# A change to a kernel

A Trainium2 kernel in Tile for eight cores. Each change is traced through the code before it is run; then its result is given, and at the end why.

## The reference

~~~python
import numpy as np
import jax
import jax.numpy as jnp
def _softmax(x, axis=-1):
    return jax.nn.softmax(x, axis=axis)
def _gelu(x):
    return jax.nn.gelu(x, approximate=True)
def _silu(x):
    return jax.nn.silu(x)
def _sigmoid(x):
    return jax.nn.sigmoid(x)
def _layernorm(x, axis=-1, eps=1e-05):
    m = jnp.mean(x, axis=axis, keepdims=True)
    v = jnp.var(x, axis=axis, keepdims=True)
    return (x - m) / jnp.sqrt(v + eps)
def _scatter_add(tgt, idx, src, axis=0):
    return tgt.at[idx].add(src)
def _segment_sum(src, seg, n):
    return jax.ops.segment_sum(src, seg, n)
kernel_name = 'mk_cond_resid_d2_seqx_r2_6e4bb0'
def setup_float32(seed: int=0):
    np.random.seed(seed)
    _w = jnp.asarray
    def _rec_inputs():
        import jax
        import jax.numpy as jnp
        _rk = jax.random.key(0)
        x = -1.528e-05 + 0.9999 * jax.random.normal(jax.random.fold_in(_rk, 1), (128, 128, 512), jnp.float32)
        _lenS = 128 - jax.random.randint(jax.random.fold_in(_rk, 7), (128,), 0, max(1, 128 // 4) + 1, jnp.int32)
        _lenS2 = 128 - jax.random.randint(jax.random.fold_in(_rk, 8), (128,), 0, max(1, 128 // 4) + 1, jnp.int32)
        cond_1024 = -0.00608245 + 1.00131 * jax.random.normal(jax.random.fold_in(_rk, 11), (128, 512), jnp.float32)
        return (x, cond_1024)
    x, cond_1024 = _rec_inputs()
    def _L0_cond_setup():
        import jax, jax.numpy as jnp
        import numpy as np
        LATENT = 512
        key = jax.random.key(0)
        k1, k2, k3, k4 = jax.random.split(key, 4)
        B, T, D = (64, 256, LATENT)
        h_t = jax.random.normal(k1, (B, D), dtype=jnp.float32)
        z = jax.random.normal(k2, (B, T, D), dtype=jnp.float32)
        bound = 1.0 / np.sqrt(2 * D)
        W = jax.random.uniform(k3, (D, 2 * D), minval=-bound, maxval=bound, dtype=jnp.float32)
        b = jax.random.uniform(k4, (D,), minval=-bound, maxval=bound, dtype=jnp.float32)
        alpha = jnp.full((D,), 0.1, dtype=jnp.float32)
        return {'h_t': h_t, 'z': z, 'W': W, 'b': b, 'alpha': alpha}
    _L0_cond_all = _L0_cond_setup()
    _L0_cond_in = {k: v for k, v in _L0_cond_all.items() if k in ('W', 'b', 'alpha')}
    del _L0_cond_all
    def _L1_cond_setup():
        import jax, jax.numpy as jnp
        import numpy as np
        N, T, D, H = (64, 256, 512, 512)
        key = jax.random.key(0)
        k1, k2, k3, k4 = jax.random.split(key, 4)
        x = jax.random.normal(k1, (N, T, D), dtype=jnp.float32)
        h0 = jax.random.normal(k2, (N, H), dtype=jnp.float32)
        Wx = jax.random.normal(k3, (D, H), dtype=jnp.float32) / jnp.sqrt(jnp.float32(D))
        Wh = jax.random.normal(k4, (H, H), dtype=jnp.float32) / jnp.sqrt(jnp.float32(H))
        b = jnp.zeros((H,), dtype=jnp.float32)
        return {'x': x, 'h0': h0, 'Wx': Wx, 'Wh': Wh, 'b': b}
    _L1_cond_all = _L1_cond_setup()
    _L1_cond_in = {k: v for k, v in _L1_cond_all.items() if k in ('Wx', 'Wh', 'b')}
    del _L1_cond_all
    return {'x': x, 'cond_1024': cond_1024, 'L0_cond_W': _L0_cond_in['W'], 'L0_cond_b': _L0_cond_in['b'], 'L0_cond_alpha': _L0_cond_in['alpha'], 'L1_cond_Wx': _L1_cond_in['Wx'], 'L1_cond_Wh': _L1_cond_in['Wh'], 'L1_cond_b': _L1_cond_in['b']}
def reference_float32(x, cond_1024, L0_cond_W, L0_cond_b, L0_cond_alpha, L1_cond_Wx, L1_cond_Wh, L1_cond_b):
    import jax
    import jax.numpy as jnp
    def _L0_cond_ref(h_t, z, W, b, alpha):
        import jax, jax.numpy as jnp
        import numpy as np
        LATENT = 512
        D = h_t.shape[-1]
        Wh = W[:, :D]
        Wz = W[:, D:]
        leak = 1.0 - alpha
        def step(h, z_t):
            gate = jax.nn.sigmoid(h @ Wh.T + z_t @ Wz.T + b)
            h_new = jnp.tanh(h * leak + gate * z_t)
            return (h_new, h_new)
        _, hs = jax.lax.scan(step, h_t, jnp.swapaxes(z, 0, 1))
        return jnp.swapaxes(hs, 0, 1)
    def _L1_cond_ref(x, h0, Wx, Wh, b):
        import jax, jax.numpy as jnp
        import numpy as np
        N, T, D, H = (64, 256, 512, 512)
        xw = jnp.einsum('ntd,dh->nth', x, Wx) + b
        def step(prev_h, xw_t):
            next_h = jnp.tanh(xw_t + prev_h @ Wh)
            return (next_h, next_h)
        _, hs = jax.lax.scan(step, h0, jnp.swapaxes(xw, 0, 1))
        return jnp.swapaxes(hs, 0, 1)
    x = x + _L0_cond_ref(cond_1024, x, L0_cond_W, L0_cond_b, L0_cond_alpha)
    x = x + _L1_cond_ref(x, cond_1024, L1_cond_Wx, L1_cond_Wh, L1_cond_b)
    return x
_drawn_inputs = setup_float32
def setup_float32(seed=0):
    import zlib
    import numpy as np
    out = dict(_drawn_inputs(seed))
    spreads = {'L0_cond_alpha': (0.10000000149011612, 0.6), 'L1_cond_b': (0.0, 0.1)}
    factors = {'L0_cond_b': 26.719}
    for name, (base, spread) in spreads.items():
        noise = np.random.default_rng([zlib.crc32(name.encode()), seed]).standard_normal(out[name].shape)
        drawn = base * np.exp(spread * noise) if base else spread * noise
        out[name] = jnp.asarray(drawn.astype(out[name].dtype))
    for name, factor in factors.items():
        out[name] = (out[name] * factor).astype(out[name].dtype)
    return out
def setup_inputs():
    return {k: jnp.asarray(v).astype(jnp.bfloat16) for k, v in setup_float32(0).items()}
def reference(**inputs):
    out = reference_float32(**{k: v.astype(jnp.float32) for k, v in inputs.items()})
    return jax.tree.map(lambda v: v.astype(jnp.bfloat16), out)
~~~

## The kernel

This version passes the check below.

~~~python
from concourse import bass, mybir
F32 = mybir.dt.float32
BF = mybir.dt.bfloat16
ACTF = mybir.ActivationFunctionType
ALU = mybir.AluOpType
ENG = mybir.EngineType
T = 128
NB = 16
D = 512
B = 16
LAG = 5
def input_shard_spec():
    return {
        "x": (("core_a", "core_b", "hbm"), None, None),
        "cond_1024": (("core_a", "core_b", "hbm"), None),
    }
def kernel(tc, ins, outs):
    nc = tc.nc
    out = outs[0]
    x = ins["x"]
    pe, act, dve, pool, sp = nc.tensor, nc.scalar, nc.vector, nc.gpsimd, nc.sync
    from contextlib import ExitStack
    es = ExitStack()
    with es:
        cst = es.enter_context(tc.tile_pool(name="cst", bufs=1))
        recvp = es.enter_context(tc.tile_pool(name="recvp", bufs=1))
        ring = es.enter_context(tc.tile_pool(name="ring", bufs=1))
        psum = es.enter_context(tc.tile_pool(name="psum", bufs=1, space=bass.MemoryType.PSUM))
        ident = cst.tile([128, 128], BF, name="ident")
        wT = cst.tile([128, 8, 512], BF, name="wT")
        wx = cst.tile([128, 4, 512], BF, name="wx")
        wh = cst.tile([128, 4, 512], BF, name="wh")
        wnat = [cst.tile([128, 1024], BF, name=f"wnat{o}") for o in range(4)]
        zeros = cst.tile([128, 512], BF, name="zeros")
        condn = cst.tile([16, 512], BF, name="condn")
        small = cst.tile([12, 128], BF, name="small")
        cols = cst.tile([128, 12], F32, name="cols")
        leak = cst.tile([128, 4, 16], F32, name="leak")
        b1rep = cst.tile([128, 2, 4, 16], BF, name="b1rep")
        b0rep = cst.tile([128, 4, 8, 16], BF, name="b0rep")
        warm = cst.tile([128, 8], F32, name="warm")
        hinit = cst.tile([128, 4, 16], BF, name="hinit")
        GRP = ((0, 1), (1, 3), (3, 4))
        sg = [cst.tile([128, 16 * (b - a), 2], F32, name=f"sg{a}") for a, b in GRP]
        PIECES = [(8 * j, 8) for j in range(NB - 3)] + [(104, 4), (108, 4), (112, 4), (116, 4), (120, 4), (124, 2), (126, 2)]
        recv_b = [recvp.tile([128, 8, 512], BF, name=f"recv{j}") for j in range(NB)]
        recv = [recv_b[a // 8][16 * (a % 8):16 * (a % 8 + n)] for a, n in PIECES]
        def ptile(shape, dt, tag, bufs=1):
            return psum.tile(shape, dt, name=tag, tag=tag, bufs=bufs)
        def rtile(shape, dt, tag, bufs):
            return ring.tile(shape, dt, name=tag, tag=tag, bufs=bufs)
        u1 = ptile([128, 4, 8, 1, 16], F32, "u1")
        u2 = [ptile([128, 8, 2, 16], F32, f"u2{r}") for r in range(2)]
        u3 = ptile([128, 4, 8, 1, 16], F32, "u3")
        wbank = [ptile([128, 2, 4, 4, 16], F32, f"w{r}") for r in range(2)]
        def u_blk(g, j):
            if g == 1:
                return u2[j % 2]
            return (u1, u2, u3)[g][:, j % 4]
        def u_m(m, j):
            g, mm = ((0, 0), (1, 0), (1, 1), (2, 0))[m]
            return u_blk(g, j)[:, :, mm, :]
        xs_t = {}
        def load_x(j, eng=None):
            t = rtile([128, 512], BF, "xs", 4)
            (eng or sp).dma_start(out=t[:], in_=x[:, 8 * j:8 * j + 8, :].rearrange("b t d -> t b d"))
            xs_t[j] = t
        xT_t, ZL_t, H0_t, X1_t, H1_t, YT_t, Y_t = ({} for _ in range(7))
        tt = ptile([128, 2, 4, 128], BF, "tt")
        def in_transpose(j, c):
            if c == 0:
                xT_t[j] = rtile([128, 4, 8, 16], BF, "xT", 4)
            pe.transpose(tt[:, 0, c, :], xs_t[j][:, 128 * c:128 * c + 128], ident[:])
        def in_evac(j, c, n=1):
            dve.tensor_copy(xT_t[j][:, c:c + n].rearrange("p c t b -> p c (t b)"), tt[:, 0, c:c + n, :])
        def zfill(j, c):
            if c == 0:
                ZL_t[j] = rtile([128, 8, 4, 16, 2], F32, "ZL", 3)
            pool.tensor_copy(ZL_t[j][:, :, c, :, 0], xT_t[j][:, c, :, :])
        def ubias(j, m, eng=None):
            (dve.tensor_copy if eng is None else eng.copy)(u_m(m, j), b0rep[:, m])
        def proj0(j, m, k):
            pe.matmul(u_m(m, j), wT[:, 4 + k, 128 * m:128 * m + 128], xT_t[j][:, k],
                      start=False, stop=False, skip_group_check=True)
        def wsl(a, b, m):
            q, i0 = divmod(a, 4)
            sl = slice(i0, i0 + b - a)
            if q == T // 4 - 1 and m >= 2:
                return u2[0][:, sl, m - 2, :]
            return wbank[q % 2][:, 0, sl, m, :]
        def wbias(q, h):
            s = slice(2 * h, 2 * h + 2)
            dve.tensor_copy(wbank[q % 2][:, 0, s], b1rep[:])
        def wbias_last(half):
            dst = wbank[1][:, 0, :, 0:2, :] if half == 0 else u2[0][:, 0:4]
            dve.tensor_copy(dst, b1rep[:, 0:1, 2 * half:2 * half + 2, :].to_broadcast([128, 4, 2, 16]))
        def proj1(a, b, m, k):
            j, i0 = divmod(a, 8)
            pe.matmul(wsl(a, b, m), wx[:, k, 128 * m:128 * m + 128],
                      X1_t[j][:, k, i0:i0 + b - a, :],
                      start=False, stop=False, skip_group_check=True)
        def h0_prev(t, k):
            if t == 0:
                return hinit[:, k, :]
            j, i = divmod(t - 1, 8)
            return H0_t[j][:, k, i, :]
        def h1_prev(t, k):
            if t == 0:
                return hinit[:, k, :]
            j, i = divmod(t - 1, 8)
            return H1_t[j][:, k, i, :]
        def hl(t):
            j, i = divmod(t, 8)
            src = hinit[:] if t == 0 else H0_t[(t - 1) // 8][:, :, (t - 1) % 8, :]
            dve.tensor_tensor(ZL_t[j][:, i, :, :, 1], src, leak[:], ALU.mult)
        def mm0(t, k, m):
            j, i = divmod(t, 8)
            pe.matmul(u_m(m, j)[:, i, :], wT[:, k, 128 * m:128 * m + 128], h0_prev(t, k),
                      start=False, stop=False, skip_group_check=True)
        PH1 = [(0, 0), (0, 1), (0, 2), (0, 3)]
        PH2 = [(1, 0), (2, 0), (1, 1), (2, 1)]
        PH3 = [(3, 0), (3, 1), (1, 2), (2, 2), (3, 2), (1, 3), (2, 3), (3, 3)]
        v3 = None
        def l0_sig(t):
            j, i = divmod(t, 8)
            for g, (a, b) in enumerate(GRP):
                act.activation(sg[g][:, :, 1], u_blk(g, j)[:, i].rearrange("p c b -> p (c b)"), ACTF.Sigmoid)
        def l0_scan(t, vt):
            j, i = divmod(t, 8)
            for g, (a, b) in enumerate(GRP):
                dve.tensor_tensor_scan(vt[g][:].rearrange("p n w -> p (n w)"),
                                       sg[g][:].rearrange("p n w -> p (n w)"),
                                       ZL_t[j][:, i, a:b].rearrange("p c b w -> p (c b w)"),
                                       0.0, ALU.mult, ALU.add)
        def l0_tanh(t, vt):
            j, i = divmod(t, 8)
            if i == 0:
                H0_t[j] = rtile([128, 4, 8, 16], BF, "H0", 3)
            for g, (a, b) in enumerate(GRP):
                act.activation(H0_t[j][:, a:b, i, :], vt[g][:, :, 1].rearrange("p (c b) -> p c b", c=b - a), ACTF.Tanh)
        def x1add(a, b):
            j, i = divmod(a, 8)
            if i == 0:
                X1_t[j] = rtile([128, 4, 8, 16], BF, "X1", 4)
            s = slice(i, i + b - a)
            pool.tensor_tensor(X1_t[j][:, :, s, :], xT_t[j][:, :, s, :], H0_t[j][:, :, s, :], ALU.add)
        def mm1(t, m, k):
            q, i = divmod(t, 4)
            if q < T // 4 - 1:
                pe.matmul(wbank[q % 2][:, :, i, m, :], wh[:, k, 128 * m:128 * m + 128],
                          h1_prev(t, k).unsqueeze(1).to_broadcast([128, 2, 16]),
                          start=False, stop=False, skip_group_check=True)
            else:
                pe.matmul(wsl(t, t + 1, m)[:, 0], wh[:, k, 128 * m:128 * m + 128], h1_prev(t, k),
                          start=False, stop=False, skip_group_check=True)
        def l1_act(t, half=None):
            q, i = divmod(t, 4)
            j, i8 = divmod(t, 8)
            if i8 == 0:
                H1_t[j] = rtile([128, 4, 8, 16], BF, "H1", 3)
            if half is None:
                act.activation(H1_t[j][:, :, i8, :], wbank[q % 2][:, 0, i, :, :], ACTF.Tanh)
            else:
                src = wbank[1][:, 0, i, 0:2, :] if half == 0 else u2[0][:, i]
                act.activation(H1_t[j][:, 2 * half:2 * half + 2, i8, :], src, ACTF.Tanh)
        def ysum(a, b, cs=slice(0, 4)):
            j, i = divmod(a, 8)
            if j not in YT_t:
                YT_t[j] = rtile([128, 4, 8, 16], BF, "YT", 3)
                if j >= NB - 3:
                    pool.memset(YT_t[j][:], 0.0)
            s = slice(i, i + b - a)
            dve.tensor_tensor(YT_t[j][:, cs, s, :], X1_t[j][:, cs, s, :], H1_t[j][:, cs, s, :], ALU.add)
        def out_pe(j, c):
            if j not in Y_t:
                Y_t[j] = rtile([128, 512], BF, "Y", 3)
            pe.transpose(tt[:, 1, c, :], YT_t[j][:, c].rearrange("p t b -> p (t b)"), ident[:])
        def out_evac(p, c, n=1):
            a, st = PIECES[p]
            j, i = divmod(a, 8)
            r = slice(16 * i, 16 * (i + st))
            dve.tensor_copy(Y_t[j][r, 128 * c:128 * (c + n)].rearrange("p (c n) -> p c n", n=128), tt[r, 1, c:c + n, :])
        cc = es.enter_context(tc.collective(replica_groups=[list(range(8))], shared_outs=[r[:] for r in recv_b], sems=len(PIECES)))
        def send(p):
            a, n = PIECES[p]
            inc = cc.remote_dma_broadcast_einops(recv[p], Y_t[a // 8][16 * (a % 8):16 * (a % 8 + n)], remote_sem=cc.sems[p], repeat="R p f -> S p R f")
            cc.wait_inc(cc.sems[p], inc, acquire=[recv[p]])
        def store(p, steps=None, eng=None):
            a, n = PIECES[p]
            if n == 8:
                for r in range(8):
                    sp.dma_start(out=out[16 * r:16 * r + 16, a:a + 8, :].rearrange("b t d -> t b d"),
                                 in_=recv[p][:, r, :])
            else:
                for t in (steps or range(n)):
                    (eng or sp).dma_start(out=out[:, a + t, :].rearrange("(r b) d -> b r d", r=8),
                                          in_=recv[p][16 * t:16 * t + 16])
        def zero_bank(tile, n=1, w=512):
            for _ in range(n):
                pe.matmul(tile, zeros[:, 0:128], zeros[:, 0:w], start=True, stop=False, skip_group_check=True)
        W = ins["L0_cond_W"]
        with tc.manual_schedule(engines={ENG.PE, ENG.Activation, ENG.DVE, ENG.Pool}):
            sp.dma_start(out=wnat[0][:], in_=W[0:128, :])
            act.dma_start(out=wnat[1][:], in_=W[128:256, :])
            load_x(0)
            act.dma_start(out=wnat[2][:], in_=W[256:384, :])
            sp.dma_start(out=small[0:4, :], in_=ins["L0_cond_b"][:].rearrange("(c p) -> c p", c=4))
            act.dma_start(out=condn[:], in_=ins["cond_1024"][:, :])
            sp.dma_start(out=wnat[3][:], in_=W[384:512, :])
            dve.memset(zeros[:], 0.0)
            dve.memset(ident[:], 1.0)
            pool.affine_select(out=ident[:], in_=ident[:], pattern=[[-1, 128]], compare_op=ALU.is_equal,
                               fill=0.0, base=0, channel_multiplier=1)
            act.activation(warm[:], zeros[:, 0:8], ACTF.Sigmoid)
            sp.dma_start(out=small[4:8, :], in_=ins["L0_cond_alpha"][:].rearrange("(c p) -> c p", c=4))
            sp.dma_start(out=small[8:12, :], in_=ins["L1_cond_b"][:].rearrange("(c p) -> c p", c=4))
            load_x(1)
            sp.dma_start(out=wx[:], in_=ins["L1_cond_Wx"][:, :].rearrange("(k p) o -> p k o", p=128))
            load_x(2)
            sp.dma_start(out=wh[:], in_=ins["L1_cond_Wh"][:, :].rearrange("(k p) o -> p k o", p=128))
            for g in range(3):
                dve.memset(sg[g][:], 0.0)
            for u in (u1, u3):
                zero_bank(u[:].rearrange("p r t c b -> p (r t c b)"), 2)
            for u in u2:
                zero_bank(u[:].rearrange("p t c b -> p (t c b)"), 1, 256)
            def wtr(o, hf):
                n = 2 * o + 1 - hf
                pt = ptile([128, 2, 4, 128], BF, "v3") if n % 3 == 2 else \
                    wbank[n % 3][:].bitcast(BF).rearrange("p a t m b -> p (a t m b)").rearrange(
                        "p (a c n) -> p a c n", a=2, c=4)
                for kk in range(4):
                    pe.transpose(pt[:, 0, kk, :], wnat[o][:, 128 * (4 * hf + kk):128 * (4 * hf + kk) + 128], ident[:])
                (dve.tensor_copy if hf else act.copy)(wT[:, 4 * hf:4 * hf + 4, 128 * o:128 * o + 128], pt[:, 0])
            def pr(m):
                for k in range(4):
                    proj0(0, m, k)
            wtr(0, 1)
            wtr(0, 0)
            wtr(1, 1)
            for c in range(4):
                in_transpose(0, c)
            in_evac(0, 0, 4)
            for c in range(4):
                zfill(0, c)
            wtr(1, 0)
            pc = tt[:].rearrange("p a c n -> p a (c n)")
            for c in range(4):
                pe.transpose(pc[:, 1, 16 * c:16 * c + 16], condn[:, 128 * c:128 * c + 128], ident[:16, :16])
            pe.transpose(pc[:, 1, 64:76], small[:], ident[:12, :12])
            dve.tensor_copy(hinit[:].rearrange("p c b -> p (c b)"), pc[:, 1, 0:64])
            dve.tensor_copy(cols[:], pc[:, 1, 64:76])
            dve.tensor_copy(b0rep[:].rearrange("p m t b -> p m (t b)"), cols[:, 0:4].unsqueeze(2).to_broadcast([128, 4, 128]))
            for m in range(4):
                ubias(0, m, act)
            dve.tensor_scalar(leak[:], cols[:, 4:8].unsqueeze(2).to_broadcast([128, 4, 16]), -1.0, 1.0, ALU.mult, ALU.add)
            wtr(2, 1)
            wtr(2, 0)
            pr(0)
            pr(1)
            hl(0)
            wtr(3, 1)
            wtr(3, 0)
            pr(2)
            pr(3)
            dve.tensor_copy(b1rep[:], cols[:, 8:12].unsqueeze(1).unsqueeze(3).to_broadcast([128, 2, 4, 16]))
            for q in (0, 1):
                zero_bank(wbank[q][:].rearrange("p a t m b -> p (a t m b)"))
            hole = []
            for t in range(T):
                j, i = divmod(t, 8)
                i4 = t % 4
                if i == 0 and j + 3 < NB:
                    load_x(j + 3)
                if i4 == 3 and t < T - 1:
                    x1add(t - 3, t)
                if t >= T - 2:
                    x1add(*((T - 4, T - 2) if t == T - 2 else (T - 2, T - 1)))
                late = [(0, 3)] if i == 3 else []
                ev = []
                if t < T:
                    for km in PH1:
                        if km not in late:
                            mm0(t, *km)
                for f in hole:
                    f()
                hole = []
                c = i // 2
                tr = []
                if t < 2:
                    for cc_ in (2 * t, 2 * t + 1):
                        tr.append(lambda cc_=cc_: in_transpose(1, cc_))
                    ev.append(lambda t=t: in_evac(1, 2 * t, 2))
                elif j == 0 and i in (2, 3, 4, 5):
                    tr.append(lambda i=i: in_transpose(2, i - 2))
                    ev.append(lambda i=i: in_evac(2, i - 2))
                elif j > 0 and i % 2 == 0 and j + 2 < NB:
                    tr.append(lambda j=j, c=c: in_transpose(j + 2, c))
                    ev.append(lambda j=j, c=c: in_evac(j + 2, c))
                if t < 109:
                    jo, io = divmod(t - 13, 8)
                    op = [(jo, io // 2)] if jo >= 0 and io % 2 == 0 else []
                else:
                    op = {109: [(12, 0)], 110: [(12, 1)], 111: [(12, 2), (12, 3)]}.get(t, [])
                    p, ip = divmod(t - 113, 4)
                    if p >= 0 and ip < 2:
                        op = [(13 + p, 0)] if ip == 0 else [(13 + p, 1), (13 + p, 2), (13 + p, 3)]
                for p, c in op:
                    tr.append(lambda p=p, c=c: out_pe(PIECES[p][0] // 8, c))
                if op:
                    ev.append(lambda p=op[0][0], c=op[0][1], n=len(op): out_evac(p, c, n))
                if t < T:
                    for km in PH2 + PH3 + late:
                        mm0(t, *km)
                    v3 = ptile([128, 16, 2], F32, "v3")
                    vt = [rtile([128, 16, 2], F32, "v1", 1), rtile([128, 32, 2], F32, "v2", 1), v3]
                    l0_sig(t)
                    if j + 1 < NB and i in (1, 2, 5):
                        ubias(j + 1, {1: 1, 2: 0, 5: 2}[i], act)
                    l0_scan(t, vt)
                    l0_tanh(t, vt)
                    if j + 1 < NB and i == 2:
                        ubias(j + 1, 3, act)
                    if i4 in (2, 3) and t < T - 2:
                        wbias(t // 4, i4 - 2)
                    if t in (T - 7, T - 3):
                        wbias_last(1 if t == T - 7 else 0)
                    if t + 1 < T:
                        hl(t + 1)
                if t > 0 and i4 == 0 and t <= T:
                    x1add(t - 1, t)
                la, lb = [], []
                s = t - LAG
                if 0 <= s < T:
                    la = [lambda m=m, k=k: mm1(s, m, k) for m in range(4) for k in range(4)]
                if i4 in (0, 1):
                    q = t // 4 - 1
                    if 0 <= q < T // 4:
                        lb = [lambda q=q, n=n: proj1(4 * q, 4 * q + 4, n // 4, n % 4) for n in (range(0, 9) if i4 == 0 else range(9, 16))]
                        if i4 == 0:
                            hole, lb = lb[7:], lb[:7]
                if t >= T - 2:
                    lb = [lambda n=n: proj1(T - 4, T - 2, n // 4, n % 4)
                          for n in (range(0, 4) if t == T - 2 else range(4, 16))]
                if j + 1 < NB:
                    pl, ph = {1: ([], [(1, 0)]), 2: ([(1, 1), (1, 2)], [(1, 3)]),
                              3: ([(0, 0), (0, 1), (0, 2)], [(3, 0)]), 5: ([], [(3, 1)]),
                              6: ([(2, 0), (2, 1)], [(3, 2)]), 7: ([(2, 2), (2, 3), (0, 3)], [(3, 3)])}.get(i, ([], []))
                    lb += [lambda j=j, m=m, k=k: proj0(j + 1, m, k) for m, k in pl]
                    hole += [lambda j=j, m=m, k=k: proj0(j + 1, m, k) for m, k in ph]
                if t < LAG:
                    need = 1600 - 256 - (64 if i4 in (0, 1) else 128) * len(lb) - (256 if t < 2 else 128) - 128
                    dz = wbank[1][:, 1].rearrange("p t m b -> p (t m b)")
                    while need > 0:
                        n = min(need, 256)
                        lb.append(lambda n=n, dz=dz: pe.matmul(dz[:, 0:n], zeros[:, 0:128], zeros[:, 0:n], start=False, stop=False,
                                                        skip_group_check=True))
                        need -= n
                head = 8 if i4 == 0 or t == T - 2 else 9 if i == 3 else 0
                for f in la[:head]:
                    f()
                la = la[head:]
                na, nb = len(la), len(lb)
                ia = 0
                for ib in range(nb):
                    upto = (ib * na) // nb
                    for f in la[ia:upto]:
                        f()
                    ia = max(ia, upto)
                    lb[ib]()
                for f in la[ia:] + tr:
                    f()
                for e in ev:
                    e()
                if 0 <= s < T:
                    l1_act(s)
                if j == 0 and i in (2, 3, 4, 5):
                    zfill(1, i - 2)
                if 0 < j < NB - 1:
                    for c in {0: (0,), 2: (1,), 4: (2, 3)}.get(i, ()):
                        zfill(j + 1, c)
                if j < NB - 1 and i == 6:
                    dve.tensor_copy(warm[:, 0:1], ZL_t[j + 1][:, 0, 3, 0:1, 0])
                if t % 2 == 0 and t >= 6:
                    ysum(t - 6, t - 4)
                if t == 112:
                    p = 12
                elif t < 113:
                    p = (t - 20) // 8 if t >= 20 and i == 4 and t < 109 else None
                else:
                    p = 13 + (t - 115) // 4 if i4 == 3 and t >= 115 else None
                if p is not None:
                    send(p)
                    store(p)
            dve.tensor_tensor(X1_t[NB - 1][:, :, 7, :], xT_t[NB - 1][:, :, 7, :], H0_t[NB - 1][:, :, 7, :], ALU.add)
            for m in range(4):
                for k in range(4):
                    mm1(T - 5, m, k)
            l1_act(T - 5)
            for m in range(4):
                for k in range(4):
                    proj1(T - 2, T, m, k)
            def flush(p, c0, c1):
                for c in range(c0, c1):
                    out_pe(NB - 1, c)
                out_evac(p, c0, c1 - c0)
            ysum(T - 6, T - 4)
            for t in range(T - 4, T):
                for kk in (0, 2):
                    for mm in ((0, 1, 2, 3),) if kk == 0 else ((0, 1), (2, 3)):
                        for m in mm:
                            for k in (kk, kk + 1):
                                mm1(t, m, k)
                        if kk == 2:
                            l1_act(t, mm[0] // 2)
                if t == T - 4:
                    flush(17, 0, 4)
                    send(17)
                    store(17)
                if t == T - 3:
                    ysum(T - 4, T - 2)
                if t == T - 2:
                    flush(18, 0, 4)
                    send(18)
            for hf in (0, 1):
                ysum(T - 2, T, slice(2 * hf, 2 * hf + 2))
                flush(19, 2 * hf, 2 * hf + 2)
            send(19)
            for p in (18, 19):
                store(p, (0,), sp)
                store(p, (1,), act)
~~~

## The check

Each version is built for the chip and then run in the instruction-level simulator with its race detector on. The run must end, and the outputs must be finite and agree with the reference within bounds. A version can fail by a data race, a semaphore race, a deadlock, NaN or inf, wrong values, a read of memory that it has not written, or a refusal by the build. The simulator fills memory that was never written with NaN and refuses most reads of bytes that still belong to an earlier tile. Tile gives a tile its slot at its first write; tiles of one tag take their slots in the order in which the code first writes them, while other ready work may be reordered; a deadlock over slots is found when the kernel is built.

## Change 1, to the kernel above

~~~diff
--- before.py
+++ after.py
@@ -400,10 +400,10 @@
             for m in range(4):
                 for k in range(4):
                     proj1(T - 2, T, m, k)
-            def flush(p, c0, c1):
-                for c in range(c0, c1):
-                    out_pe(NB - 1, c)
-                out_evac(p, c0, c1 - c0)
+            fin = [u[:].rearrange("p r t c b -> p (r t c b)")[:, 0:256].rearrange("p (c n) -> p c n", n=128) for u in (u1, u3)]
+            def fin_pe(src, c, first):
+                pe.matmul(fin[c // 2][:, c % 2, :], src[NB - 1][:, c].rearrange("p t b -> p (t b)"), ident[:],
+                          start=first and c % 2 == 0, stop=False, skip_group_check=True)
             ysum(T - 6, T - 4)
             for t in range(T - 4, T):
                 for kk in (0, 2):
@@ -414,17 +414,29 @@
                         if kk == 2:
                             l1_act(t, mm[0] // 2)
                 if t == T - 4:
-                    flush(17, 0, 4)
+                    for c in (0, 1):
+                        out_pe(NB - 1, c)
+                if t == T - 3:
+                    for c in (2, 3):
+                        out_pe(NB - 1, c)
+                    out_evac(17, 0, 4)
                     send(17)
                     store(17)
-                if t == T - 3:
                     ysum(T - 4, T - 2)
                 if t == T - 2:
-                    flush(18, 0, 4)
+                    for c in (0, 1, 2):
+                        out_pe(NB - 1, c)
+                if t == T - 1:
+                    out_pe(NB - 1, 3)
+                    out_evac(18, 0, 4)
                     send(18)
+                    for c in range(4):
+                        fin_pe(X1_t, c, True)
             for hf in (0, 1):
-                ysum(T - 2, T, slice(2 * hf, 2 * hf + 2))
-                flush(19, 2 * hf, 2 * hf + 2)
+                for c in (2 * hf, 2 * hf + 1):
+                    fin_pe(H1_t, c, False)
+                (act.copy if hf else dve.tensor_copy)(
+                    Y_t[NB - 1][96:128, 256 * hf:256 * hf + 256].rearrange("p (c n) -> p c n", n=128), fin[hf][96:128])
             send(19)
             for p in (18, 19):
                 store(p, (0,), sp)
~~~

### Trace

1. Inventory of the diff.
 - Hunk 1 removes `flush` and adds `fin`. It holds two views of columns 0:256 of `u1` and `u3`, each shaped [128, 2, 128] in fp32.
 - `fin_pe` multiplies a [128, 128] slice of X1 or H1 by `ident` into one half of a `fin` view. `start` is set only for even c.
 - Hunk 2 splits piece 17's transposes over T-4 and T-3, and its evacuation, send and store move to T-3.
 - Piece 18's transposes split over T-2 and T-1, and its evacuation and send move to T-1. The X1 products follow.
 - The final loop drops `ysum(T-2, T)` and `flush(19)`. H1 products now accumulate, and rows 96:128 of `Y_t[15]` are copied out by VectorE (hf=0) and ScalarE (hf=1).

2. Shapes of `fin`. `u1` is [128,4,8,1,16] fp32, which is 512 columns: 2048 bytes, one bank. `[:, 0:256]` split with n=128 gives [128,2,128], so `fin[c // 2][:, c % 2, :]` is [128,128]: columns 0:128 for even c and 128:256 for odd c. The list holds u1 then u3, so c=0,1 go to u1 and c=2,3 to u3. No new PSUM tile is made, so the eight banks (u1, u20, u21, u3, w0, w1, tt, v3) stay eight. That is exactly the bank count.

3. Operand legality. `src[NB - 1][:, c].rearrange("p t b -> p (t b)")` is [128 features, 128 (t b)] bf16, and `ident` is [128,128] bf16. The product lhsT.T @ ident is [(t b), feature] in fp32. Row 16*6=96 begins t=126, so rows 96:128 are steps 126 and 127, which is `PIECES[19]=(126, 2)`. The destination columns `256*hf : 256*hf+256` are features of c=2hf and 2hf+1. The mapping is right for both halves.

4. Are u1 and u3 still live when overwritten? Block 15 uses `u1[:, 3]` and `u3[:, 3]`, and the last reader is `l0_sig(127)`. `ubias(j+1)` and `proj0(j+1)` are guarded by `j + 1 < NB`, so nothing refills them. The layer-1 tail borrows `u2[0]`, a separate bank. `fin_pe(X1_t, ...)` reads step 127 of X1, written from `H0_t[15][:, :, 7, :]`, which comes after that sigmoid. The dependency chain closes any overlap between the sigmoid's read and the new clear.

5. Accumulation bits, run by hand.
 - These banks carry set bits from thousands of `start=False` matmuls and hold old gate sums.
 - c=0: `start=True` writes u1 columns 0:128 over all four quadrants. The Trainium skill's PSUM page states that this clears the bits of the whole 2 KiB bank, beyond the bytes written.
 - c=1: `start=False` finds clear bits in columns 128:256, overwrites the stale gate data and sets the bits. c=2 and c=3 repeat this on u3.
 - Then `fin_pe(H1_t, c, False)` passes `first=False`, so `start` is False. It meets set bits and adds.
 - Could c=1 be issued before c=0? All four come from one loop on PE under `manual_schedule`, and the same page says TensorE matmuls start and complete in program order. Could the second half start with another clear and lose the first? `c % 2 == 0` makes one clear per bank, and both happen in the X1 pass. The final value is X1+H1 in each half.

6. Is X1 complete?
 - Block 15 covers 120..127: `x1add(120,123)` at t=123, `x1add(123,124)` at 124, `(124,126)` at 126, `(126,127)` at 127.
 - Step 127 is written by the VectorE `tensor_tensor` after the main loop. All eight steps exist before T-1's `fin_pe`.
 - The full-width product therefore reads no unwritten column, even for rows that are never copied out.

7. Is H1 complete? The main loop ends with s=122. `l1_act(T-5)` gives 123, and the tail gives 124..127 in two halves. For c=0,1 half 0 of step 127 is needed, for c=2,3 half 1. Both are issued in the t=T-1 iteration, before the final loop. Tile adds the ScalarE-to-PE wait from these accesses.

8. Piece 17, with `ysum(T-6, T-4)` preceding the loop. YT steps 0..3 are filled, and 4..7 are zero from `pool.memset`. Transposes c=0,1 go to `tt[:,1,0:2]` at T-4, and c=2,3 at T-3. `out_evac(17,0,4)` reads rows 0:64. Could `ysum(T-4, T-2)` change YT between c=1 and c=2? It stands after all four transposes and the send, so program order gives a plain write-after-read for Tile to guard.

9. Piece 18. `ysum(T-4, T-2)` needs H1 of 125, written by `l1_act(125)` in that T-3 iteration. Transposes c=0,1,2 run at T-2 and c=3 at T-1. `out_evac(18,0,4)` reads rows 64:96 (i=4, st=2). Is any `tt` block overwritten before its evacuation? Piece 17's evacuation is traced before piece 18's first transpose, and no other `tt` writer remains in the tail. Each transpose covers a whole 128-wide block.

10. Removed `ysum(T-2, T)`. Does another reader need YT steps 6,7? Only the old piece 19 did. Piece 18 copies rows 64:96 alone, so zeros in rows 96:128 of `tt` never leave PSUM.

11. New copies. ScalarE copies `fin[1][96:128]` to bf16 SBUF and VectorE copies `fin[0][96:128]`. Source and destination both start at partition 96, with 32 partitions and [2,128] free elements. PSUM reads of fp32 are open to both engines, and the narrow dtype lies in SBUF. Could PE collide with a reader? While VectorE reads u1, PE's next products (c=2,3) go to u3, and ScalarE's read of u3 needs those products. Two banks, no shared access.

12. Y and the sends. `Y_t[15]` is created in `out_pe` at T-4 and first written by `out_evac(17)`, still after `Y_t[14]`'s first write. Rows are 0:64, 64:96 and 96:128 for the three sends, so a pending send of piece 18 does not read what the last copies write. `send(19)` now depends on two writers, VectorE and ScalarE. It is traced after both, and Tile derives both waits. The internals of `remote_dma_broadcast_einops` are not printed.

13. Waiting cycles. PE's T-1 tail waits on YT (already summed), X1 and H1. ScalarE's last copy waits on PE, and PE's H1 products wait on earlier ScalarE tanh. VectorE's evacuation of piece 18 precedes its `fin[0]` copy, and neither feeds the T-1 recurrence. Send order 17, 18, 19 is the same on every core. No cycle appears.

14. Numerics. X1 and H1 are bf16, identity products are exact, and the sum is fp32 before a single bf16 rounding. That is as close as the former path.

15. Weighing. No fault was found. The riskiest access is the odd-c product with `start=False` over stale gate sums. The line `start=first and c % 2 == 0`, clearing the whole bank, closes it. The forecast is a pass, with a small remainder for the unseen send helper's handling of two writers.

Verdict before the run: it passes the check (chance of passing: 88 in 100).

### Result

The version passed the check.

## Why change 1 passed

A near version gave wrong values:

~~~text
AssertionError: relative error 7.790275e-02 > 2e-2
assert 0.07790275315084759 < 0.02
~~~

From that version to this one:

~~~diff
--- before.py
+++ after.py
@@ -404,5 +404,5 @@
             def fin_pe(src, c, first):
                 pe.matmul(fin[c // 2][:, c % 2, :], src[NB - 1][:, c].rearrange("p t b -> p (t b)"), ident[:],
-                          start=first, stop=False, skip_group_check=True)
+                          start=first and c % 2 == 0, stop=False, skip_group_check=True)
             ysum(T - 6, T - 4)
             for t in range(T - 4, T):
~~~

The weak place is the order of two accumulation groups sharing a bank. `fin_pe(X1_t, c, True)` runs for all four c before any `fin_pe(H1_t, c, False)`, and c=0,1 share `u1`, c=2,3 share `u3`. The deciding rule is on the Trainium skill's PSUM page: a starting matmul clears the written-bits of its whole 2 KiB bank in the quadrants it writes, not only of its own columns.

The line `start=first and c % 2 == 0` gives each bank one clear, before either half holds a partial sum. The odd half then finds clear bits, overwrites the old gate sums, and both H1 products add.

The near version has `start=first`. The X1 product of c=1 clears the bits that c=0 had just set, so the later H1 product of c=0 overwrites X1 instead of adding; c=2 fares the same under c=3. Only H1 is left in features 0:128 and 256:384 of steps 126 and 127, a 1/128 share of the output. The values stay finite, which fits `relative error 7.790275e-02 > 2e-2`; the message names no elements, so the location is likely, from the code.

The trace in hindsight. The forecast was right. Step 5 decided it: it followed the bits through c=0, c=1 and the H1 pass, and asked what a second clear would do.

Step 5 also says "thousands of `start=False` matmuls". Recounted, `u1` and `u3` each take 512 from `mm0` and 64 from `proj0`, so 576 per bank and 1152 in both. The bits are set all the same.

Step 12 left the internals of `remote_dma_broadcast_einops` open. The pass settles, in the simulator, that the last send waits for both writers of rows 96:128. It likewise settles the closed suspicions of steps 4, 9 and 11 there; a chip run is not run.

To carry over. When two accumulation groups are open at once in different columns of one PSUM bank and in the same quadrants, check that only the first matmul issued there starts with a clear, because on trn2 a clear reaches the whole bank in the written quadrants and turns the other group's next add into an overwrite.
